# A change to a kernel

A Trainium2 kernel in Tile. Each change is traced through the code before it is run; then its result is given, and at the end why.

## The kernel

This version passes the check below. Parts that the changes do not touch are left out, as marked.

~~~python
from contextlib import ExitStack
import numpy as np
import concourse.bass as bass
import concourse.tile as tile
from concourse import mybir
from concourse.masks import make_identity
from concourse._compat import with_exitstack
F32 = mybir.dt.float32
I32 = mybir.dt.int32
U32 = mybir.dt.uint32
AF = mybir.ActivationFunctionType
ALU = mybir.AluOpType
AX = mybir.AxisListType
P = 128
B, T, D = 8, 256, 128
NT = B * T
NG = 4
GT = NT // NG
HT = NT // 2
TILE, BLOCK = 64, 8
NEG = -1.0e30
class Lane:
    def __init__(self, tc, ctx, i):
        self.i = i
        self.small = ctx.enter_context(tc.tile_pool(name=f"small{i}", bufs=3))
        self.x = ctx.enter_context(tc.tile_pool(name=f"x{i}", bufs=2))
        self.ps = ctx.enter_context(tc.tile_pool(name=f"ps_{i}", bufs=2, space=bass.MemoryType.PSUM))
        self.work = None
@with_exitstack
def tile_post_ln_blocks(ctx: ExitStack, tc: tile.TileContext, I, out: bass.AP):
    nc = tc.nc
    V, S, G, PE = nc.vector, nc.scalar, nc.gpsimd, nc.tensor
    const = ctx.enter_context(tc.tile_pool(name="const", bufs=1))
    xtp = ctx.enter_context(tc.tile_pool(name="xtp", bufs=4))
    lanes = [Lane(tc, ctx, i) for i in range(2)]
    dram = ctx.enter_context(tc.tile_pool(name="dram", bufs=1, space=bass.MemoryType.DRAM))
    def bank(pool):
        return pool.tile([P, 512], F32, tag=pool.name, name=pool.name)
    def quarters(t):
        return t.rearrange("p (a b) -> p a b", b=P)
    def load(pool, key, tag=None):
        ap = I[key]
        t = pool.tile(list(ap.shape), F32, tag=tag or key, name=tag or key)
        nc.sync.dma_start(out=t, in_=ap)
        return t
    def load_row(pool, key):
        n = I[key].shape[1]
        t = pool.tile([P, n], F32, tag=key, name=key)
        nc.sync.dma_start(out=t, in_=I[key].partition_broadcast(P))
# ... lines 50 to 67 stand in the diff
        for j in range(4):
# ... lines 69 to 75 stand in the diff
    def transpose4(src, pool):
        ps = quarters(bank(pool))
        for j in range(4):
            PE.transpose(ps[:, j, :], src[:, j, :], ident)
        return ps
    x, xT = [None] * NG, [None] * NG
    acc = [None] * NG
    def tokens(ln, src, tag="x"):
        t = ln.x.tile([P, 4, D], F32, tag=tag, name=tag)
        normalize(ln, t, src)
        return t
    def transposed(ln, src, pool, tag, bufs=None):
        t = pool.tile([P, GT], F32, tag=tag, name=tag, bufs=bufs)
# ... lines 89 to 92 left out
        xT[g] = transposed(ln, x[g], xtp, "xT")
# ... lines 94 to 97 left out
        xT[g] = transposed(ln, x[g], ln.x, "xi", 1)
    def l0_attn(x):
        TB = 16
        cols = [slice(32 * c, 32 * c + 32) for c in range(4)]
        low, high = slice(0, 64), slice(64, 128)
        with ExitStack() as es:
            wp = es.enter_context(tc.tile_pool(name="l0w", bufs=1))
            wk = es.enter_context(tc.tile_pool(name="l0k", bufs=2))
# ... lines 106 to 124 left out
            for g in range(NG):
# ... lines 126 to 134 left out
                for h in range(2):
                    i = 2 * g + h
                    src = ps[:, 2 * h : 2 * h + 2, :].rearrange("p a (b u) -> p (a b) u", u=2)
                    for u in range(2):
                        for e in range(2):
                            S.activation(
                                xd[:, :, u, e, i], src[:, :, u], AF.Copy,
                                scale=normd[:, 2 * u + e : 2 * u + e + 1],
                            )
                    V.tensor_scalar(xnT[:, :, :, i], src, normw, None, ALU.mult)
            ps_m = es.enter_context(tc.tile_pool(name="ps_s", bufs=4, space=bass.MemoryType.PSUM))
# ... lines 146 to 203 left out
            for g in range(NG):
                xb = wk.tile([P, 4, D], F32, tag="sq", name="xb")
# ... lines 206 to 220 left out
    def l0_experts(half):
# ... lines 222 to 225 left out
        def down(w, h, g, begin, end):
            PE.matmul(acc[g], lhsT=w, rhs=h, start=begin, stop=end, skip_group_check=True)
        for u in range(units):
            c = u % chunk
            if c == 0:
# ... lines 231 to 233 left out
                wd = mp.tile([P, chunk, P], F32, tag="wd", name="wd")
# ... lines 235 to 239 left out
            for i, g in enumerate(half):
                pu = bank(ps_m)
                PE.matmul(pu, lhsT=wu[:, c, :], rhs=xT[g], start=True, stop=True)
                h = mp.tile([P, GT], F32, tag="h", name="h", bufs=4)
                S.activation(h, pu, AF.Gelu)
                V.tensor_tensor(h, h, bc[:, i * GT : (i + 1) * GT], ALU.mult)
                todo.append((wd[:, c, :], h, g, u == 0, u == units - 1))
                if len(todo) > 2:
                    down(*todo.pop(0))
        while todo:
            down(*todo.pop(0))
    def to_dram(ln, g, comb_d, cg, n):
        ps = bank(ln.ps)
        for j in range(4):
            PE.transpose(ps[:n, j * P : (j + 1) * P], cg[:, j, :], ident)
        ct = ln.route.tile([P, GT], F32, tag="ct", name="ct")[:n]
# ... lines 256 to 274 stand in the diff
            if h == 0:
                PE.matmul(ps[:, 1, :], lhsT=ones[:, :P], rhs=sel[:, 0, :], start=False, stop=True, skip_group_check=True)
            else:
                PE.matmul(ps, lhsT=ones[:, :P], rhs=sums[:, :2, :], start=False, stop=True, skip_group_check=True)
            S.copy(rk[:, 2 * h : 2 * h + 2, :], ps)
        pc = bank(ln.ps)[:, :n]
        PE.matmul(pc, lhsT=ones[:, :P], rhs=sums[:, 2, :], start=True, stop=True)
        cnt = pp.tile([P, 160], F32, tag=f"cnt{g % 2}", name="cnt")[:, :n]
        V.tensor_copy(cnt, pc)
        upto[g], count[g] = rk, cnt
    def plan(half, r):
        n = r.n
# ... lines 287 to 321 stand in the diff
            V.max(out=p8[:, j, :], in_=at[:, j, :])
        p, q, rw = (ln.pick.tile([P, 4, k], U32, tag=f"pl{i}_{k}", name=f"pl{i}") for i in range(3))
        V.tensor_scalar(p, p8[:, :, :k], -1.0, None, ALU.add)
        V.tensor_scalar(rw, p, P - 1, 2, ALU.bitwise_and, ALU.logical_shift_left)
        V.tensor_scalar(q, p, 7, 3, ALU.logical_shift_right, ALU.bitwise_and)
        V.tensor_tensor(rw, rw, q, ALU.bitwise_or)
        V.tensor_scalar(p, p, 0xFFFFFFFF - (TILE * BLOCK - 1), None, ALU.bitwise_and)
        V.tensor_tensor(rw, rw, p, ALU.bitwise_or)
        row[g] = rw
        for j in range(4):
            for c in range(k):
                i = G.indirect_dma_start(
# ... lines 334 to 342 left out
        for j in range(4):
            for c in range(k):
                V.scalar_tensor_tensor(
                    junk, at[:, j, :], p8[:, j, c : c + 1], weight[g][:, j, :], ALU.is_equal, ALU.mult,
                    accum_out=w8[:, j, c : c + 1],
                )
        share[g] = w8
        wg, wu, wd = r.shared
# ... lines 351 to 356 left out
        py = quarters(bank(ln.ps))
        for j in range(4):
            PE.matmul(py[:, j, :], lhsT=h_[:, j * P : (j + 1) * P], rhs=wd, start=True, stop=True)
# ... lines 360 to 362 left out
    def silu2(pool, m, ps, w, src):
        ps = ps[:m]
        PE.matmul(ps, lhsT=w, rhs=src, start=True, stop=True)
        t = pool.tile([P, GT], F32, tag="sh", name="sh", bufs=1)[:m]
        S.activation(t, ps, AF.Tanh, scale=0.5)
        V.scalar_tensor_tensor(t, t, 1.0, ps, ALU.add, ALU.mult)
# ... lines 369 to 378 stand in the diff
                tc.add_manual_dep(
# ... lines 380 to 425 stand in the diff
            got = gp.tile([P, 8, D], F32, tag="got", name="got")
            for c in range(r.k):
                G.indirect_dma_start(
                    got[:, c, :], None, made[g // 2][: r.places, :], bass.IndirectOffsetOnAxis(row[g][:, j, c : c + 1], 0)
                )
# ... lines 431 to 435 left out
        xT[g] = transposed(ln, x[g], ln.x, "xi", 1)
    def top_k(ln, dst, vals, work, n, k):
        m8 = ln.small.tile([P, 8], F32, tag="m8", name="m8")
        w2 = ln.route.tile([P, 168], F32, tag="m_rep", name="m_rep", bufs=2)[:, : n + 8 - k]
        V.max(out=m8, in_=work)
        if k < 8:
            V.memset(m8[:, k:], NEG)
        V.match_replace(out=w2, in_to_replace=m8, in_values=work, imm_value=2.0 * NEG)
# ... lines 444 to 446 left out
        ps = bank(ln.ps)[:, : 4 * n].rearrange("p (a b) -> p a b", b=n)
# ... lines 448 to 451 left out
        return ln.route.tile([P, 56], F32, tag=tag, name=tag)[:, : 4 * n].rearrange("p (a b) -> p a b", b=n)
    def parts(ln, tag, *sizes):
        t = ln.work.tile([P, sum(4 * n for n in sizes)], F32, tag=tag, name=tag)
        at, out = 0, []
        for n in sizes:
            out.append(t[:, at : at + 4 * n].rearrange("p (a b) -> p a b", b=n))
            at += 4 * n
        return out
# ... lines 460 to 468 left out
    def l0_route(ln, g):
        lg, sel, ex = route_tile(ln, 14, "r1"), route_tile(ln, 8, "r2"), route_tile(ln, 8, "r3")
        ps = logits_of(ln, g, router0, 8)
# ... lines 472 to 480 left out
    def l1_route(ln, g):
        sc, ms, sel = parts(ln, "at", 64, 66, 64)
        S.activation(sc, logits_of(ln, g, routed1.router, 64), AF.Sigmoid)
        V.tensor_tensor(sc, sc, bias1.unsqueeze(1).to_broadcast([P, 4, 64]), ALU.add)
        gs = ln.small.tile([P, 4, 12], F32, tag="gs", name="gs")
# ... lines 486 to 503 left out
    def l2_route(ln, g):
        pr, sel, rk = parts(ln, "zb", 160, 160, 160)
# ... lines 506 to 521 left out
    def l1_attn(es):
        H, L = 16, 64
        sc = 1.0 / np.sqrt(8.0)
        wp = es.enter_context(tc.tile_pool(name="a1w", bufs=1))
        for ln in lanes:
            ln.work = es.enter_context(tc.tile_pool(name=f"a1k{ln.i}", bufs=1))
        wkT, wksT, wvT, wgT, wpT, qblk = (
            load(wp, "A1_" + k) for k in ("wk", "wks", "wv", "wg", "wp", "q")
        )
        cos, sin, cmask, bmask = (load(wp, "A1_" + k) for k in ("cos", "sin", "cmask", "bmask"))
        def run(ln, g):
            wk = ln.work
            kT = wk.tile([P, 4, L], F32, tag="kT", name="kT")
# ... lines 535 to 541 stand in the diff
            t = wk.tile([P, 4, L], F32, tag="rope", name="rope")
            for h in range(2):
# ... lines 544 to 550 stand in the diff
                    pv[:, h, :], lhsT=xa[:, 2 * h : 2 * h + 2, :].rearrange("p a b -> p (a b)"), rhs=wvT,
                    start=True, stop=True,
                )
            S.copy(vs, pv[:, :2, :])
            for jj in range(4):
                ps = bank(ln.ps).rearrange("p (j a c) -> p j a c", j=2, c=L)
                for j in range(2):
                    PE.matmul(ps[:, j], lhsT=qblk[:, 2 * jj + j, :], rhs=kT, start=True, stop=True)
                ps = ps.rearrange("p j a c -> p (j a) c")
                s = wk.tile([P, 8, L], F32, tag="s", name="s", bufs=2)
                V.scalar_tensor_tensor(
                    s, ps, sc, cmask.unsqueeze(1).to_broadcast([P, 8, L]), ALU.mult, ALU.add
# ... lines 563 to 569 stand in the diff
                V.reciprocal(z, z)
                V.tensor_tensor(s, s, bc_last(z, L), ALU.mult)
                pt = transpose4(s.rearrange("p (a n) c -> p a (n c)", n=2), ln.ps)
                S.copy(
                    pT[:, :, 2 * jj : 2 * jj + 2, :].rearrange("p b j c -> p j b c"),
                    pt.rearrange("p (j b) c -> p j b c", j=2),
                )
            xb = wk.tile([P, 4, D], F32, tag="xb", name="xb")
            wT = wk.tile([P, GT], F32, tag="wT", name="wT")
            for b in range(2):
                at = wk.tile([P, 8, D], F32, tag="at", name="at")
# ... lines 581 to 586 left out
                for h in range(2):
                    i = 2 * b + h
                    gs = wk.tile([P, H, L], F32, tag="gs", name="gs", bufs=2)
                    m = ln.small.tile([P, H], F32, tag="gm", name="gm")
                    for q in range(2):
                        pg = bank(ln.ps).rearrange("p (h l) -> p h l", l=L)
                        PE.matmul(
                            pg, lhsT=xT[g][:, i * P : (i + 1) * P],
                            rhs=wgT[:, q * 512 : (q + 1) * 512], start=True, stop=True,
                        )
                        mq = m[:, 8 * q : 8 * q + 8]
                        V.tensor_reduce(mq, pg, AX.X, ALU.max)
                        V.tensor_tensor(gs[:, 8 * q : 8 * q + 8, :], pg, bc_last(mq, L), ALU.subtract)
                    S.activation(gs, gs, AF.Exp, scale=sc)
# ... lines 601 to 607 stand in the diff
                        )
                        S.copy(gT[:, 4 * q : 4 * q + 4, h * P : (h + 1) * P], pt)
                pw = bank(ln.ps)[:, :T]
                for j in range(8):
                    PE.matmul(pw, lhsT=at[:, j, :], rhs=gT[:, j, :], start=(j == 0), stop=(j == 7))
                S.copy(wT[:, b * T : (b + 1) * T], pw)
            po = quarters(bank(ln.ps))
            for j in range(4):
                PE.matmul(po[:, j, :], lhsT=wT[:, j * P : (j + 1) * P], rhs=wpT, start=True, stop=True)
            V.tensor_tensor(xb, po, x[g], ALU.add)
            mixed(ln, g, xb)
        return run
    def l2_attn(es):
        H, DK, DV = 4, 32, 64
        wp = es.enter_context(tc.tile_pool(name="a2w", bufs=1))
# ... lines 623 to 629 stand in the diff
            qT = wk.tile([P, GT], F32, tag="qT", name="qT")
            kT = wk.tile([P, GT], F32, tag="kT", name="kT")
            z = small.tile([P, 4, H], F32, tag="z", name="z")
            V.tensor_tensor(
                z, logits_of(ln, g, wgk, H), bgk.unsqueeze(1).to_broadcast([P, 4, H]), ALU.add
            )
            e = small.tile([P, 4, H], F32, tag="e", name="e")
            S.activation(e, z, AF.Abs)
            S.activation(e, e, AF.Exp, scale=-1.0)
            S.activation(e, e, AF.Ln, bias=1.0)
            V.tensor_scalar(z, z, 0.0, None, ALU.min)
# ... lines 641 to 647 stand in the diff
                PE.matmul(pc[:, 2 * b + 1, :], lhsT=tri[:, P:], rhs=z[:, 2 * b, :], start=True, stop=False)
                PE.matmul(pc[:, 2 * b + 1, :], lhsT=tri[:, :P], rhs=z[:, 2 * b + 1, :], start=False, stop=True)
            ncum = small.tile([P, 4, H], F32, tag="ncum", name="ncum")
            V.tensor_scalar(ncum, pc, -1.0, None, ALU.mult)
            for w, t, f in ((wq, qT, DK**-0.5), (wkk, kT, 1.0)):
                ps = bank(ln.ps)
                PE.matmul(ps, lhsT=w, rhs=xT[g], start=True, stop=True)
                S.activation(t, ps, AF.Copy, scale=f)
            vs = wk.tile([P, 4, H * DV], F32, tag="vs", name="vs")
            gw = wk.tile([P, 4, H, DV], F32, tag="gw", name="gw")
            for j in range(4):
# ... lines 659 to 669 stand in the diff
                c0, c1 = b * T, b * T + P
                decs = []
                for h in range(H):
                    pd = bank(ln.ps)
                    PE.matmul(pd[:, :T], lhsT=zb[:, 2 * b, h, :], rhs=tri, start=True, stop=False)
                    PE.matmul(pd[:, P:T], lhsT=zb[:, 2 * b + 1, h, :], rhs=tri[:, :P], start=False, stop=True)
# ... lines 676 to 688 left out
                    decs.append(dec)
                po = bank(ln.ps)
                for h, dec in enumerate(decs):
                    hv = slice(h * DV, (h + 1) * DV)
                    o0, o1 = po[:, h * DV : (h + 1) * DV], po[:, 256 + h * DV : 256 + (h + 1) * DV]
# ... lines 694 to 696 left out
                o = wk.tile([P, 8, DV], F32, tag="o", name="o", bufs=2)
                po = po.rearrange("p (a d) -> p a d", d=DV)
                S.activation(o, po, AF.Square)
                ms = small.tile([P, 8], F32, tag="ms", name="ms")
# ... lines 701 to 709 stand in the diff
            py = quarters(bank(ln.ps))
            for b in range(2):
                for t in range(2):
                    for k in range(2):
                        PE.matmul(
                            py[:, 2 * b + t, :], lhsT=oTs[b][:, 2 * t + k, :], rhs=wo[:, k, :],
                            start=(k == 0), stop=(k == 1),
                        )
            V.tensor_tensor(xb, py, x[g], ALU.add)
            mixed(ln, g, xb)
        return run
    def l3_attn(es):
        H, DH, DEPTH = 8, 16, 6
        wp = es.enter_context(tc.tile_pool(name="a3w", bufs=1))
        ww = es.enter_context(tc.tile_pool(name="a3l", bufs=2))
        for ln in lanes:
            ln.work = es.enter_context(tc.tile_pool(name=f"a3k{ln.i}", bufs=1))
        lnp = {k: load(wp, "A3_" + k) for k in ("ln1_w", "ln1_b", "ln2_w", "ln2_b")}
        hmask = load(wp, "A3_hmask")
        bo = load_row(wp, "A3_bo")
        def normed(ln, src, k, i):
# ... lines 731 to 739 stand in the diff
            wk, small = ln.work, ln.small
            nT = normed(ln, y, "ln1", i)
            qs = wk.tile([P, 4 * H, DH], F32, tag="qs", name="qs")
            vs = wk.tile([P, 4, D], F32, tag="vs", name="vs")
            for hf in range(2):
                ps = bank(ln.ps).rearrange("p (s j d) -> p s j d", s=2, j=2)
                for j in range(2):
                    c = (2 * hf + j) * P
                    PE.matmul(ps[:, :, j, :], lhsT=nT[:, c : c + P], rhs=wqv, start=True, stop=True)
                qp = ps[:, 0, :, :].rearrange("p j (h d) -> p (j h) d", d=DH)
                qh = qs[:, 2 * H * hf : 2 * H * (hf + 1), :]
                m = small.tile([P, 2 * H], F32, tag="qm", name="qm")
                V.tensor_reduce(m, qp, AX.X, ALU.max)
                V.tensor_tensor(qh, qp, bc_last(m, DH), ALU.subtract)
                S.copy(vs[:, 2 * hf : 2 * hf + 2, :], ps[:, 1, :, :])
            S.activation(qs, qs, AF.Exp)
# ... lines 756 to 762 stand in the diff
            nm = small.tile([P, 2], F32, tag="nm", name="nm")
            kz = small.tile([P, 2], F32, tag="kz", name="kz")
            V.tensor_reduce(nm, pk.rearrange("p (b t) -> p b t", b=2), AX.X, ALU.max, negate=True)
            for b in range(2):
                S.activation(
                    ek[:, b, :], pk[:, b * T : (b + 1) * T], AF.Exp, bias=nm[:, b : b + 1],
                    accum_out=kz[:, b : b + 1],
# ... lines 770 to 772 left out
            S.copy(ks, transpose4(ek.rearrange("p b (t c) -> p (b t) c", c=P), ln.ps))
            qT = wk.tile([P, GT], F32, tag="qT", name="qT")
# ... lines 775 to 789 left out
                )
            aT = wk.tile([P, GT], F32, tag="aT", name="aT")
            S.copy(aT, pa)
            po = quarters(bank(ln.ps))
# ... lines 794 to 810 stand in the diff
                    PE.matmul(
                        po[:, j, :], lhsT=hT[:, f, j * P : (j + 1) * P], rhs=w2[:, f, :],
                        start=(f == 0), stop=(f == 3),
                    )
            y2 = wk.tile([P, 4, D], F32, tag="y2", name="y2")
            V.tensor_tensor(y2, po, y1, ALU.add)
            return y2
        def run(half):
            y = {g: x[g] for g in half}
            for i in range(DEPTH):
                w = [load(ww, f"A3_{k}{i}", tag=k) for k in ("wqv", "wk", "wo", "w1", "w2")]
                for g in half:
                    y[g] = layer(lanes[g % 2], y[g], i, *w)
            for g in half:
                ln = lanes[g % 2]
                xb = ln.work.tile([P, 4, D], F32, tag="zn", name="xb")
# ... lines 827 to 829 left out
    def l3_ffn(es):
        H, DH, SEG = 8, 16, 64
        width = [D >> e for e in range(4)]
        sc = D**-0.5
        wp = es.enter_context(tc.tile_pool(name="f3w", bufs=1))
        wq, wkk, wv, wo, nw, nb, qb, kb = (
# ... lines 836 to 838 left out
        for ln in lanes:
# ... lines 840 to 843 left out
        ob = wp.tile([P, 2, D], F32, tag="ob", name="ob")
        G.memset(ob, 0.0)
        for e in range(4):
            nc.sync.dma_start(
                out=ob[(e % 2) * SEG : (e % 2 + 1) * SEG, e // 2, : width[e]],
                in_=I["F3_ob"][:, : width[e]].partition_broadcast(SEG),
            )
        def run(ln, g, banks):
            wk = ln.work
            turn = [0]
            def score():
                turn[0] += 1
                return bank(banks[turn[0] % len(banks)])
# ... lines 857 to 863 stand in the diff
            for w, bias, t in ((wq, qb, q), (wkk, kb, k)):
                for r in range(2):
                    ps = score().rearrange("p (b e c) -> p b e c", b=2, e=4)
                    for e in range(4):
                        m = width[e]
                        PE.matmul(ps[:, :, e, :], lhsT=w[:m, r, :], rhs=nT[:m, :, e, :], start=True, stop=True)
                    S.activation(
                        t[:, r, :], ps.rearrange("p b e c -> p (b e c)"), AF.Identity, bias=bias[:, r : r + 1]
                    )
            pv = quarters(bank(ln.ps))
# ... lines 874 to 886 left out
            at = wk.tile([P, 4, D], F32, tag="qs", name="at")
            for b in range(2):
# ... lines 889 to 903 left out
                for r in range(2):
# ... lines 905 to 914 left out
                    po = bank(ln.ps)[:, :T]
# ... lines 916 to 934 left out
            xb = wk.tile([P, 4, D], F32, tag="y1", name="xb")
            for t in range(2):
# ... lines 937 to 942 left out
                for s in range(2):
                    m, sp = width[2 * t + s], slice(s * SEG, (s + 1) * SEG)
# ... lines 945 to 950 left out
    first, second = (0, 1), (2, 3)
    def stage(shut, run, route, half, r):
        for g in half:
            ln = lanes[g % 2]
# ... lines 955 to 957 left out
        plan(half, r)
    def gather1(ln, g):
        gather(ln, g, routed1)
    def gather2(ln, g):
        gather(ln, g, routed2)
    with ExitStack() as moe:
        mw = moe.enter_context(tc.tile_pool(name="moe_s", bufs=1, side="right"))
# ... lines 965 to 970 stand in the diff
            xp = es.enter_context(tc.tile_pool(name="x0", bufs=NG))
            for g in range(NG):
                x0.append(xp.tile([P, 4, D], F32, tag="x0", name="x0"))
                nc.sync.dma_start(
                    out=x0[g], in_=I["x"][g * GT : (g + 1) * GT, :].rearrange("(j p) d -> p j d", p=P)
                )
            router0, upper = load(mw, "F0_router"), load(mw, "upper")
# ... lines 978 to 1001 stand in the diff
        with ExitStack():
            for ln in lanes:
                ln.route = rs.enter_context(tc.tile_pool(name=f"route{ln.i}", bufs=1, side="right"))
            es = rs.enter_context(ExitStack())
            with ExitStack() as dense:
                mp = dense.enter_context(tc.tile_pool(name="moe", bufs=2, side="right"))
                for g in range(NG):
                    l0_route(lanes[g % 2], g)
                l0_experts(first)
                run = l1_attn(es)
                stage(close, run, l1_route, first, routed1)
                l0_experts(second)
            sp = moe.enter_context(tc.tile_pool(name="sp", bufs=2, side="right"))
# ... lines 1015 to 1031 left out
    last = l3_ffn(ctx)
# ... lines 1033 to 1035 left out
    more = [ctx.enter_context(tc.tile_pool(name=f"ps_x{i}", bufs=2, space=bass.MemoryType.PSUM)) for i in range(2)]
    for g in second:
        last(lanes[g % 2], g, [lanes[g % 2].ps, more[g % 2]])
def _layout(d):
# ... lines 1040 to 1047 left out
    zb = np.zeros((16, 8, 2, 8, 64), f)
# ... lines 1049 to 1077 left out
    o["A1_q"] = z.reshape(P, 8, P)
    inv = f(1.0) / f(10000.0) ** (np.arange(0, 8, 2, dtype=f) / f(8))
    pos = (128 * np.arange(2)[:, None] + np.arange(64)[None]).astype(f)
    ang = pos[None] * inv[(np.arange(P) % 8) // 2][:, None, None]
    o["A1_cos"] = np.cos(ang).astype(f)
    o["A1_sin"] = (np.sin(ang) * np.where(np.arange(P) % 2, 1, -1)[:, None, None]).astype(f)
    lat = np.arange(P)
    o["A1_cmask"] = np.where(np.arange(64)[None] <= lat[:, None] % 64, 0, NEG).astype(f)
    o["A1_bmask"] = (
        (2 * np.arange(8)[None, :, None] + lat[:, None, None] // 64) == lat[None, None, :] // 8
# ... lines 1088 to 1108 stand in the diff
    o["A2_mask"] = np.where(later, 0, NEG).astype(f)
    for k in ("ln1_w", "ln1_b", "ln2_w", "ln2_b"):
        o["A3_" + k] = a["L3_attn_" + k].T
    o["A3_bo"] = a["L3_attn_bo"].reshape(1, -1)
    o["A3_hmask"] = (lat[:, None] // 16 == lat[None] // 16).astype(f)
    for i in range(6):
        o[f"A3_wqv{i}"] = np.concatenate([a["L3_attn_wq"][i], a["L3_attn_wv"][i]], 1)
        for k in ("wk", "wo", "w1"):
            o[f"A3_{k}{i}"] = a["L3_attn_" + k][i]
        o[f"A3_w2{i}"] = rows_of(a["L3_attn_w2"][i])
    def spread(w):
        z = np.zeros(w.shape[:-1] + (2, 4, 32), w.dtype)
# ... lines 1121 to 1146 left out
~~~

## The check

Each version is built for the chip and then run in the instruction-level simulator with its race detector on. The run must end, and the outputs must be finite and agree with the reference within bounds. A version can fail by a data race, a semaphore race, a deadlock, NaN or inf, wrong values, a read of memory that it has not written, or a refusal by the build. The simulator fills memory that was never written with NaN and refuses most reads of bytes that still belong to an earlier tile. Tile gives a tile its slot at its first write; tiles of one tag take their slots in the order in which the code first writes them, while other ready work may be reordered; a deadlock over slots is found when the kernel is built. The race detector takes semaphore waits and drains, with what follows from them, as order. Queue order serves between TensorE's matmuls and transposes, except in the row-tile case below; on another engine it does not order a compute instruction's write after an earlier compute instruction's read, whatever the distance. It also counts as data races, when nothing orders them, two engines on one PSUM bank and 32-partition quadrant, reads included; two matmuls from different row tiles of one tiling mode into one bank and quadrant; and two Pool instructions in which different Q7 cores both read or both write the same 16 partitions, the cores being counted from each operand's start partition. A wait on an engine's compute instruction covers its earlier compute instructions. Most reads of SBUF or PSUM bytes last written under another tensor's name are refused, padding included.

## Change 1, to the kernel above

~~~diff
--- before.py
+++ after.py
@@ -50,18 +50,29 @@
         return t
     ident = const.tile([P, P], F32, tag="ident", name="ident")
     make_identity(nc, ident)
-    nhalf = const.tile([P, 16], F32, tag="nhalf", name="nhalf")
-    G.memset(nhalf, -0.5)
+    magic = const.tile([P, 16], U32, tag="magic", name="magic")
+    V.memset(magic, 0x5F3759E0)
     ones = const.tile([P, 160], F32, tag="ones", name="ones")
     V.memset(ones, 1.0)
     def bc_last(ap, n):
         return ap.unsqueeze(len(ap.shape)).to_broadcast(list(ap.shape) + [n])
     def inv_sqrt(ln, var, n, eps, scale=1.0):
-        t = ln.small.tile([P, n], F32, tag="rs_t", name="rs_t")
-        r = ln.small.tile([P, n], F32, tag="rs_r", name="rs_r")
-        V.tensor_scalar(t, var, scale, eps, ALU.mult, ALU.add)
-        G.tensor_tensor(out=r, in0=t, in1=nhalf[:, :n], op=ALU.pow)
-        return r
+        def t(tag, dt=F32):
+            return ln.small.tile([P, n], dt, tag=f"{tag}{n}", name=tag)
+        v, i, y, a, b = t("rs_v"), t("rs_i", U32), t("rs_y"), t("rs_a"), t("rs_b")
+        V.tensor_scalar(v, var, scale, eps, ALU.mult, ALU.add)
+        V.tensor_scalar(i, v.bitcast(U32), 1, 0xFFFFFFFF, ALU.logical_shift_right, ALU.bitwise_xor)
+        V.tensor_tensor(i, i, magic[:, :n], ALU.add)
+        g = i.bitcast(F32)
+        V.tensor_tensor(a, g, g, ALU.mult)
+        V.scalar_tensor_tensor(a, a, -1.0, v, ALU.mult, ALU.mult)
+        V.tensor_scalar(b, a, 0.375, 0.875, ALU.mult, ALU.add)
+        V.scalar_tensor_tensor(b, a, 1.0, b, ALU.add, ALU.mult)
+        V.scalar_tensor_tensor(y, b, 1.0, g, ALU.add, ALU.mult)
+        V.tensor_tensor(a, y, y, ALU.mult)
+        V.scalar_tensor_tensor(a, a, -0.5, v, ALU.mult, ALU.mult)
+        V.scalar_tensor_tensor(y, a, 1.5, y, ALU.add, ALU.mult)
+        return y
     def normalize(ln, dst, src, eps=1e-5):
         st = ln.small.tile([P, 4, 6], F32, tag="bn_st", name="bn_st")
         mv = ln.small.tile([P, 4, 2], F32, tag="bn_mv", name="bn_mv")
@@ -69,7 +80,13 @@
             V.bn_stats(st[:, j, :], src[:, j, :])
             V.bn_aggr(mv[:, j, :], st[:, j, :])
         r = inv_sqrt(ln, mv[:, :, 1], 4, eps)
-        for j in range(4):
+        off = ln.small.tile([P, 2], F32, tag="bn_off", name="bn_off")
+        V.scalar_tensor_tensor(off, mv[:, 2:, 0], -1.0, r[:, 2:], ALU.mult, ALU.mult)
+        for j in range(2):
+            S.activation(
+                dst[:, 2 + j, :], src[:, 2 + j, :], AF.Identity, bias=off[:, j : j + 1], scale=r[:, 2 + j : 3 + j]
+            )
+        for j in range(2):
             V.tensor_scalar(
                 dst[:, j, :], src[:, j, :], mv[:, j, 0:1], r[:, j : j + 1], ALU.subtract, ALU.mult
             )
@@ -256,19 +273,20 @@
         S.copy(ct, ps[:n])
         nc.sync.dma_start(out=comb_d[g // 2][:, (g % 2) * GT : (g % 2 + 1) * GT], in_=ct)
     class Routed:
-        def __init__(self, n, k, gated, keys, router, shared):
-            self.n, self.k, self.gated, self.keys = n, k, gated, keys
+        def __init__(self, name, n, k, gated, router, shared):
+            self.name, self.n, self.k, self.gated = name, n, k, gated
             self.router, self.shared = router, shared
-            self.blocks = -(-(HT * k // TILE + n) // BLOCK)
+            self.first = n // BLOCK
+            self.blocks = self.first + HT * k // TILE // BLOCK
             self.places = self.blocks * BLOCK * TILE
     chosen, upto, count, weight = [None] * NG, [None] * NG, [None] * NG, [None] * NG
     row, share = [None] * NG, [None] * NG
     placing, owner = [[], []], [None, None]
     def ranks(ln, g, sel, cg, rk, sums, n):
         chosen[g], weight[g] = sel, cg
-        G.tensor_tensor(out=sums[:, 0, :], in0=sel[:, 0, :], in1=sel[:, 1, :], op=ALU.add)
+        V.tensor_tensor(sums[:, 0, :], sel[:, 0, :], sel[:, 1, :], ALU.add)
         for j in range(2):
-            G.tensor_tensor(out=sums[:, j + 1, :], in0=sums[:, j, :], in1=sel[:, j + 2, :], op=ALU.add)
+            V.tensor_tensor(sums[:, j + 1, :], sums[:, j, :], sel[:, j + 2, :], ALU.add)
         for h in range(2):
             ps = bank(ln.ps)[:, : 2 * n].rearrange("p (a b) -> p a b", b=n)
             PE.matmul(ps, lhsT=upper, rhs=sel[:, 2 * h : 2 * h + 2, :], start=True, stop=False, skip_group_check=True)
@@ -287,35 +305,39 @@
         def t(tag, dt=F32):
             return pp.tile([P, 160], dt, tag=tag, name=tag)[:, :n]
         c0, c1 = (count[g] for g in half)
-        total, whole, size, end, begin, begin1 = t("total"), t("whole", U32), t("size"), t("end"), t("begin"), t("begin1")
-        V.tensor_tensor(total, c0, c1, ALU.add)
-        V.tensor_scalar(whole, total, TILE - 1.0, None, ALU.add)
+        whole, size, end, jump = t("whole", U32), t("size"), t("end"), t("jump")
+        V.tensor_tensor(size, c0, c1, ALU.add)
+        V.tensor_scalar(size, size, TILE - 1.0, TILE - 1.0, ALU.add, ALU.max)
+        V.tensor_copy(whole, size)
         V.tensor_scalar(whole, whole, 0xFFFFFFFF - (TILE - 1), None, ALU.bitwise_and)
-        V.tensor_copy(size, whole)
+        V.tensor_scalar(size, whole, -float(TILE), 0.0, ALU.add, ALU.max)
         V.tensor_tensor_scan(end, ones[:, :n], size, 0.0, ALU.mult, ALU.add)
-        V.tensor_tensor(begin, end, size, ALU.subtract)
-        V.tensor_tensor(begin1, begin, c0, ALU.add)
-        tiles = r.blocks * BLOCK
-        cols = -(-tiles // P)
-        et = pp.tile([P, 3], F32, tag="et", name="et")
-        for c in range(cols):
-            V.scalar_tensor_tensor(
-                total, end, tile_at[:, c : c + 1], ones[:, :n], ALU.is_le, ALU.mult, accum_out=et[:, c : c + 1]
-            )
-        ei = pp.tile([P, 3], I32, tag="ei", name="ei")
-        V.tensor_scalar(ei[:, :cols], et[:, :cols], n - 1.0, None, ALU.min)
+        et = pp.tile([P, 1], F32, tag="et", name="et")
+        own = pp.tile([P, 160], F32, tag="own_c", name="own_c")[:, :n]
+        V.scalar_tensor_tensor(own, end, tile_at, ones[:, :n], ALU.is_le, ALU.mult, accum_out=et)
+        ei = pp.tile([P, 1], I32, tag="ei", name="ei")
+        V.tensor_scalar(ei, et, n - 1.0, None, ALU.min)
         ed = owner_d[half[0] // 2]
-        nc.sync.dma_start(out=ed.rearrange("o (c p) -> p (o c)", p=P)[:, :cols], in_=ei[:, :cols])
-        own = pp.tile([1, 3 * P], I32, tag="own", name="own", bufs=2)
-        nc.sync.dma_start(out=own[:, : cols * P], in_=ed[:, : cols * P])
+        nc.sync.dma_start(out=ed.rearrange("o p -> p o"), in_=ei)
+        own = pp.tile([1, P], I32, tag="own", name="own", bufs=2)
+        nc.sync.dma_start(out=own, in_=ed)
         owner[half[0] // 2] = own
+        V.tensor_tensor(end, end, size, ALU.subtract)
+        V.scalar_tensor_tensor(jump, end, TILE * (n - 1.0), first_at[:, :n], ALU.add, ALU.subtract)
         placing[half[0] // 2] = []
-        for g, b in zip(half, (begin, begin1)):
-            place(lanes[g % 2], g, r, b)
-    def place(ln, g, r, begin):
+        for g, c in zip(half, (None, c0)):
+            place(lanes[g % 2], g, r, c, jump)
+    def place(ln, g, r, before, jump):
         n, k, h = r.n, r.k, g // 2
         at = upto[g]
-        V.tensor_tensor(at, at, begin.unsqueeze(1).to_broadcast([P, 4, n]), ALU.add)
+        if before is not None:
+            V.tensor_tensor(at, at, before.unsqueeze(1).to_broadcast([P, 4, n]), ALU.add)
+        far = parts(ln, r.spare, n)[0]
+        V.scalar_tensor_tensor(
+            far, at, float(TILE), jump.unsqueeze(1).to_broadcast([P, 4, n]), ALU.is_gt, ALU.mult
+        )
+        V.tensor_tensor(at, at, first_at[:, :n].unsqueeze(1).to_broadcast([P, 4, n]), ALU.add)
+        V.tensor_tensor(at, at, far, ALU.add)
         V.tensor_tensor(at, at, chosen[g], ALU.mult)
         p8 = ln.pick.tile([P, 4, 8], F32, tag="p8", name="p8")
         for j in range(4):
@@ -369,10 +391,12 @@
         return t
     def routed_experts(half, r):
         hf = half[0] // 2
-        gk, dk = r.keys
         wide = 2 if r.gated else 1
+        n = wide * TILE
+        numbers = []
         for blk in range(r.blocks):
             rows = slice(blk * BLOCK * TILE, (blk + 1) * BLOCK * TILE)
+            own = blk < r.first
             xb = sp.tile([P, 4, D], F32, tag="xb", name="xb", bufs=3)
             ld = nc.sync.dma_start(out=xb, in_=placed[hf][rows, :].rearrange("(p c) d -> p c d", c=4)).ins
             for i in placing[hf]:
@@ -380,46 +404,68 @@
                     ld, i.name, mybir.DependencyInfo(mybir.DependencyClass.Sync, mybir.DependencyReason.DATA),
                     reason="rows of the block",
                 )
-            wg = sp.tile([P, BLOCK, 2 * TILE], F32, tag="wg", name="wg")[:, :, : wide * TILE]
-            wd = sp.tile([P, BLOCK // 2, D], F32, tag="wd", name="wd")
-            for i in range(BLOCK):
-                e = nc.sync.value_load(
-                    owner[hf][0:1, blk * BLOCK + i : blk * BLOCK + i + 1], min_val=0, max_val=r.n - 1
-                )
-                nc.sync.dma_start(out=wg[:, i, :], in_=I[gk][bass.ds(e, 1), :, :].rearrange("e p n -> p (e n)"))
-                lo = (i % 2) * TILE
-                nc.sync.dma_start(
-                    out=wd[lo : lo + TILE, i // 2, :], in_=I[dk][bass.ds(e, 1), :, :].rearrange("e p n -> p (e n)")
-                )
+            w = sp.tile([P, BLOCK * 3 * TILE], F32, tag="w", name="w")
+            if own:
+                es = slice(blk * BLOCK, (blk + 1) * BLOCK)
+                wg = w[:, : BLOCK * n].rearrange("p (i c) -> p i c", c=n)
+                wd = w[:, BLOCK * n : BLOCK * (n + TILE)].rearrange("p (i c) -> p i c", c=D)
+                nc.sync.dma_start(out=wg, in_=I[r.name + "_wg"][:, es, :])
+                nc.sync.dma_start(out=wd, in_=I[r.name + "_wd"][:, es.start // 2 : es.stop // 2, :])
+            else:
+                wt = w[:, : BLOCK * (n + TILE)].rearrange("p (i c) -> p i c", c=n + TILE)
+                if not numbers:
+                    at = (blk - r.first) * BLOCK
+                    numbers = list(nc.values_load_multi_w_load_instructions(
+                        owner[hf][0:1, at : at + BLOCK], engines=(mybir.EngineType.SP,),
+                        min_val=0, max_val=r.n - 1,
+                        skip_runtime_bounds_check_because="a count of experts, at most the last one",
+                    )[1])
+                for i in range(BLOCK):
+                    e = numbers.pop(0)
+                    nc.sync.dma_start(
+                        out=wt[:, i, :], in_=I[r.name + "_w"][bass.ds(e, 1), :, :].rearrange("e p n -> p (e n)")
+                    )
+                wg, wd = wt[:, :, :n], wt[:, :, n:]
+            xg = sp.tile([P, GT], F32, tag="xg", name="xg")
             pt = transpose4(xb, ps_m)
-            xg = sp.tile([P, GT], F32, tag="xg", name="xg")
-            S.copy(quarters(xg), pt)
-            pg = bank(ps_m).rearrange("p (u a b) -> p u a b", u=2, b=TILE)
+            if r.gated:
+                S.copy(quarters(xg), pt)
+            else:
+                V.tensor_copy(quarters(xg), pt)
+            m = GT // 2 if own else GT
+            h = sp.tile([P, GT], F32, tag="h", name="h")[:, :m]
+            pgs = []
             for u in range(wide):
+                pg = bank(ps_m)[:, :m].rearrange("p (a b) -> p a b", b=TILE)
                 for i in range(BLOCK):
-                    lo = (i % 2) * TILE
-                    PE.matmul(
-                        pg[lo : lo + TILE, u, i // 2, :], lhsT=wg[:, i, u * TILE : (u + 1) * TILE],
-                        rhs=xg[:, i * TILE : (i + 1) * TILE], start=True, stop=True,
-                    )
-            h = sp.tile([P, BLOCK // 2, TILE], F32, tag="h", name="h")
-            S.activation(h, pg[:, 0], AF.Tanh, scale=0.5)
-            V.scalar_tensor_tensor(h, h, 1.0, pg[:, 0], ALU.add, ALU.mult)
+                    for half_ in (i % 2,) if own else range(2):
+                        PE.matmul(
+                            pg[half_ * TILE : (half_ + 1) * TILE, i // 2 if own else i, :],
+                            lhsT=wg[:, i, u * TILE : (u + 1) * TILE],
+                            rhs=xg[:, i * TILE : (i + 1) * TILE], start=True, stop=True,
+                        )
+                pgs.append(pg.rearrange("p a b -> p (a b)"))
+            S.activation(h, pgs[0], AF.Tanh, scale=0.5)
+            V.scalar_tensor_tensor(h, h, 1.0, pgs[0], ALU.add, ALU.mult)
             if r.gated:
-                V.tensor_tensor(h, h, pg[:, 1], ALU.mult)
+                V.tensor_tensor(h, h, pgs[1], ALU.mult)
+            h = h.rearrange("p (a b) -> p a b", b=TILE)
             po = quarters(bank(ps_m))
-            for i in range(BLOCK):
-                lo = (i % 2) * TILE
-                PE.matmul(
-                    po[lo : lo + TILE, i // 2, :], lhsT=h[lo : lo + TILE, i // 2, :], rhs=wd[lo : lo + TILE, i // 2, :],
-                    start=True, stop=True,
-                )
+            for i in range(0, BLOCK, 2):
+                for a in range(2):
+                    for b in (0, 1):
+                        k = slice(a * TILE, (a + 1) * TILE)
+                        if own and a != b:
+                            continue
+                        cols = slice(0, D) if own else k
+                        PE.matmul(
+                            po[b * TILE : (b + 1) * TILE, i // 2, cols],
+                            lhsT=h[k, i // 2 if own else i + b, :], rhs=wd[k, i // 2 if own else i + b, :],
+                            start=True, stop=True,
+                        )
             ob = sp.tile([P, 4, D], F32, tag="ob", name="ob")
-            if r.gated:
-                S.copy(ob, po)
-            else:
-                V.tensor_copy(ob, po)
-            nc.sync.dma_start(out=made[hf][rows, :].rearrange("(p c) d -> p c d", c=4), in_=ob)
+            S.copy(ob, po)
+            S.dma_start(out=made[hf][rows, :].rearrange("(p c) d -> p c d", c=4), in_=ob)
     def gather(ln, g, r):
         y = x[g]
         for j in range(4):
@@ -535,7 +581,7 @@
             vs = wk.tile([P, 2, D], F32, tag="vs", name="vs")
             pT = wk.tile([P, 2, 8, P], F32, tag="pT", name="pT")
             xa = wk.tile([P, 4, L], F32, tag="xa", name="xa")
-            G.tensor_copy(xa, quarters(xT[g])[:, :, :L])
+            S.copy(xa, quarters(xT[g])[:, :, :L])
             pk, pr = (bank(ln.ps)[:, : 4 * L].rearrange("p (a b) -> p a b", b=L) for _ in range(2))
             PE.matmul(pk, lhsT=wkT, rhs=xa, start=True, stop=True)
             PE.matmul(pr, lhsT=wksT, rhs=xa, start=True, stop=True)
@@ -544,7 +590,7 @@
                 k2 = kT[:, 2 * h : 2 * h + 2, :]
                 V.tensor_tensor(k2, pk[:, 2 * h : 2 * h + 2, :], cos, ALU.mult)
                 V.tensor_tensor(t[:, 2 * h : 2 * h + 2, :], pr[:, 2 * h : 2 * h + 2, :], sin, ALU.mult)
-                G.tensor_tensor(out=k2, in0=k2, in1=t[:, 2 * h : 2 * h + 2, :], op=ALU.add)
+                V.tensor_tensor(k2, k2, t[:, 2 * h : 2 * h + 2, :], ALU.add)
             pv = quarters(bank(ln.ps))
             for h in range(2):
                 PE.matmul(
@@ -563,7 +609,7 @@
                 )
                 m = ln.small.tile([P, 8], F32, tag="m", name="m")
                 V.tensor_reduce(m, s, AX.X, ALU.max)
-                G.tensor_tensor(out=s, in0=s, in1=bc_last(m, L), op=ALU.subtract)
+                V.tensor_tensor(s, s, bc_last(m, L), ALU.subtract)
                 S.activation(s, s, AF.Exp)
                 z = ln.small.tile([P, 8], F32, tag="z", name="z")
                 V.tensor_reduce(z, s, AX.X, ALU.add)
@@ -601,7 +647,7 @@
                     z = ln.small.tile([P, H], F32, tag="gz", name="gz")
                     V.tensor_reduce(z, gs, AX.X, ALU.add)
                     V.reciprocal(z, z)
-                    G.tensor_tensor(out=gs, in0=gs, in1=bc_last(z, L), op=ALU.mult)
+                    V.tensor_tensor(gs, gs, bc_last(z, L), ALU.mult)
                     for q in range(2):
                         pt = transpose4(
                             gs[:, 8 * q : 8 * q + 8, :].rearrange("p (j h) l -> p j (h l)", h=2), ln.ps
@@ -623,7 +669,8 @@
         for ln in lanes:
             ln.work = es.enter_context(tc.tile_pool(name=f"a2k{ln.i}", bufs=1))
         wq, wkk, wvg, wgk, wo = (load(wp, "A2_" + k) for k in ("wq", "wk", "wvg", "wgk", "wo"))
-        bgk, gnorm = load_row(wp, "A2_bgk"), load_row(wp, "A2_gnorm")
+        bgk, gnorm = load_row(wp, "A2_bgk"), load(wp, "A2_gnorm")
+        V.tensor_scalar(wo, wo, gnorm, 0.5, ALU.mult, ALU.mult)
         tri, cmask = load(wp, "A2_tri"), load(wp, "A2_mask")
         def run(ln, g):
             wk, small = ln.work, ln.small
@@ -641,7 +688,7 @@
             V.tensor_tensor(z, z, e, ALU.subtract)
             V.tensor_scalar(z, z, 1.0 / 16.0, None, ALU.mult)
             zb = wk.tile([P, 4, H, P], F32, tag="zb", name="zb")
-            G.tensor_copy(zb, bc_last(z, P))
+            S.copy(zb, bc_last(z, P))
             pc = bank(ln.ps)[:, : 4 * H].rearrange("p (a b) -> p a b", b=H)
             for b in range(2):
                 PE.matmul(pc[:, 2 * b, :], lhsT=tri[:, :P], rhs=z[:, 2 * b, :], start=True, stop=True)
@@ -659,11 +706,9 @@
                 ps = bank(ln.ps)
                 PE.matmul(ps, lhsT=xT[g][:, j * P : (j + 1) * P], rhs=wvg, start=True, stop=True)
                 V.tensor_copy(vs[:, j, :], ps[:, :256])
-                S.activation(gw[:, j, :, :], ps[:, 256:].rearrange("p (h d) -> p h d", d=DV), AF.Silu)
-                G.tensor_tensor(
-                    out=gw[:, j, :, :], in0=gw[:, j, :, :],
-                    in1=gnorm.unsqueeze(1).to_broadcast([P, H, DV]), op=ALU.mult,
-                )
+                pg = ps[:, 256:].rearrange("p (h d) -> p h d", d=DV)
+                S.activation(gw[:, j, :, :], pg, AF.Tanh, scale=0.5)
+                V.scalar_tensor_tensor(gw[:, j, :, :], gw[:, j, :, :], 1.0, pg, ALU.add, ALU.mult)
             xb = wk.tile([P, 4, D], F32, tag="xb", name="xb")
             oTs = []
             for b in range(2):
@@ -701,9 +746,7 @@
                 V.tensor_reduce(ms, o, AX.X, ALU.add)
                 r = inv_sqrt(ln, ms, 8, 1e-5, 1.0 / DV)
                 V.tensor_tensor(o, po, bc_last(r, DV), ALU.mult)
-                G.tensor_tensor(
-                    out=o, in0=o, in1=gw[:, 2 * b : 2 * b + 2, :, :].rearrange("p a h d -> p (a h) d"), op=ALU.mult
-                )
+                V.tensor_tensor(o, o, gw[:, 2 * b : 2 * b + 2, :, :].rearrange("p a h d -> p (a h) d"), ALU.mult)
                 oT = wk.tile([P, 4, P], F32, tag="oT", name="oT", bufs=2)
                 S.copy(oT, transpose4(o.rearrange("p (k h) d -> p k (h d)", h=2), ln.ps))
                 oTs.append(oT)
@@ -731,9 +774,9 @@
             zn = ln.work.tile([P, 4, D], F32, tag="zn", name="zn")
             normalize(ln, zn, src)
             t = ln.work.tile([P, GT], F32, tag="nT", name="nT")
-            V.tensor_scalar(
-                quarters(t), transpose4(zn, ln.ps), lnp[k + "_w"][:, i : i + 1], lnp[k + "_b"][:, i : i + 1],
-                ALU.mult, ALU.add,
+            S.activation(
+                quarters(t), transpose4(zn, ln.ps), AF.Identity,
+                bias=lnp[k + "_b"][:, i : i + 1], scale=lnp[k + "_w"][:, i : i + 1],
             )
             return t
         def layer(ln, y, i, wqv, wkk, wo, w1, w2):
@@ -756,7 +799,7 @@
             z = small.tile([P, 4 * H], F32, tag="qz", name="qz")
             V.tensor_reduce(z, qs, AX.X, ALU.add)
             V.reciprocal(z, z)
-            G.tensor_tensor(out=qs, in0=qs, in1=bc_last(z, DH), op=ALU.mult)
+            V.tensor_tensor(qs, qs, bc_last(z, DH), ALU.mult)
             pk = bank(ln.ps)
             PE.matmul(pk, lhsT=wkk, rhs=nT, start=True, stop=True)
             ek = wk.tile([P, 2, T], F32, tag="ek", name="ek")
@@ -794,17 +837,14 @@
             for j in range(4):
                 PE.matmul(po[:, j, :], lhsT=aT[:, j * P : (j + 1) * P], rhs=wo, start=True, stop=True)
             y1 = wk.tile([P, 4, D], F32, tag="y1", name="y1")
-            G.tensor_tensor(
-                out=y1, in0=y, in1=bo[:, i * D : (i + 1) * D].unsqueeze(1).to_broadcast([P, 4, D]), op=ALU.add
-            )
+            V.tensor_tensor(y1, y, bo[:, i * D : (i + 1) * D].unsqueeze(1).to_broadcast([P, 4, D]), ALU.add)
             V.tensor_tensor(y1, po, y1, ALU.add)
             nT = normed(ln, y1, "ln2", i)
             hT = wk.tile([P, 4, GT], F32, tag="hT", name="hT")
             for f in range(4):
                 ph = bank(ln.ps)
                 PE.matmul(ph, lhsT=w1[:, f * P : (f + 1) * P], rhs=nT, start=True, stop=True)
-                S.activation(hT[:, f, :], ph, AF.Copy, scale=0.01)
-                V.tensor_tensor(hT[:, f, :], ph, hT[:, f, :], ALU.max)
+                S.activation(hT[:, f, :], ph, AF.Prelu, alpha=0.01)
             po = quarters(bank(ln.ps))
             for j in range(4):
                 for f in range(4):
@@ -857,7 +897,7 @@
             zn = wk.tile([P, 4, D], F32, tag="zn", name="zn")
             normalize(ln, zn, x[g])
             nT = wk.tile([P, GT], F32, tag="nT", name="nT")
-            V.tensor_scalar(nT, transpose4(zn, ln.ps).rearrange("p j c -> p (j c)"), nw, nb, ALU.mult, ALU.add)
+            S.activation(quarters(nT), transpose4(zn, ln.ps), AF.Identity, bias=nb, scale=nw)
             nT = nT.rearrange("p (b e c) -> p b e c", b=2, e=4)
             qk = wk.tile([P, 2, 2, GT], F32, tag="hT", name="qk")
             q, k = qk[:, 0], qk[:, 1]
@@ -965,6 +1005,8 @@
         pp = moe.enter_context(tc.tile_pool(name="plan", bufs=1, side="right"))
         for ln in lanes:
             ln.pick = moe.enter_context(tc.tile_pool(name=f"pick{ln.i}", bufs=2, side="right"))
+        first_at = mw.tile([P, 160], F32, tag="first_at", name="first_at")
+        G.iota(first_at, pattern=[[TILE, 160]], base=0, channel_multiplier=0, allow_small_or_imprecise_dtypes=True)
         comb0 = [dram.tile([8, HT], F32, tag=f"comb0{h}", name=f"comb0{h}") for h in range(2)]
         x0 = []
         with ExitStack() as es:
@@ -978,24 +1020,26 @@
             tile_at = load(mw, "tile_at")
             bias1, bias2 = load_row(mw, "F1_gate_bias"), load_row(mw, "F2_bias")
             routed1 = Routed(
-                64, 6, True, ("F1_wg", "F1_wd"), load(mw, "F1_gate_w"),
+                "F1", 64, 6, True, load(mw, "F1_gate_w"),
                 tuple(load(mw, k) for k in ("F1_sg", "F1_su", "F1_sd")),
             )
             routed2 = Routed(
-                160, 8, False, ("F2_wg", "F2_wd"), load(mw, "F2_router"),
+                "F2", 160, 8, False, load(mw, "F2_router"),
                 (load(mw, "F2_sg"), None, load(mw, "F2_sd")),
             )
+            routed1.spare, routed2.spare = "xb", "gw"
             l0_attn(x0)
         places = max(routed1.places, routed2.places)
         placed = [dram.tile([places, D], F32, tag=f"placed{h}", name=f"placed{h}") for h in range(2)]
         made = [dram.tile([places, D], F32, tag=f"made{h}", name=f"made{h}") for h in range(2)]
-        owner_d = [dram.tile([1, 3 * P], I32, tag=f"owner{h}", name=f"owner{h}") for h in range(2)]
-        zero = mw.tile([P, 4 * D], F32, tag="zero", name="zero")
+        owner_d = [dram.tile([1, P], I32, tag=f"owner{h}", name=f"owner{h}") for h in range(2)]
+        zero = mw.tile([P, D], F32, tag="zero", name="zero")
         V.memset(zero, 0.0)
         for h in range(2):
             for b in range(places // (4 * P)):
                 nc.sync.dma_start(
-                    out=placed[h][b * 4 * P : (b + 1) * 4 * P, :].rearrange("(p c) d -> p (c d)", c=4), in_=zero
+                    out=placed[h][b * 4 * P : (b + 1) * 4 * P, :].rearrange("(p c) d -> p c d", c=4),
+                    in_=zero.unsqueeze(1).to_broadcast([P, 4, D]),
                 )
         ps_m = moe.enter_context(tc.tile_pool(name="ps_m", bufs=4, space=bass.MemoryType.PSUM))
         rs = moe
@@ -1088,21 +1132,25 @@
     ).astype(f)
     o["F1_gate_w"] = a["L1_ffn_gate_w"].T
     o["F1_gate_bias"] = a["L1_ffn_gate_bias"].reshape(1, 64)
-    o["F1_wg"] = np.concatenate([a["L1_ffn_eg_w"], a["L1_ffn_eu_w"]], 1).transpose(0, 2, 1)
-    o["F1_wd"] = a["L1_ffn_ed_w"].transpose(0, 2, 1)
+    def tiled(name, gates, down):
+        w = np.concatenate(gates, 1).transpose(0, 2, 1)
+        d = down.transpose(0, 2, 1)
+        o[name + "_wg"] = w.transpose(1, 0, 2)
+        o[name + "_wd"] = d.reshape(-1, P, D).transpose(1, 0, 2)
+        o[name + "_w"] = np.concatenate([w, d.reshape(-1, 64, 2, 64).transpose(0, 2, 1, 3).reshape(-1, P, 64)], 2)
+    tiled("F1", [a["L1_ffn_eg_w"], a["L1_ffn_eu_w"]], a["L1_ffn_ed_w"])
+    tiled("F2", [a["L2_ffn_w_gate"]], a["L2_ffn_w_down"])
     o["F1_sg"], o["F1_su"], o["F1_sd"] = (a[f"L1_ffn_{k}_w"].T for k in ("sg", "su", "sd"))
     o["F2_router"] = a["L2_ffn_router_w"].T
     o["F2_bias"] = a["L2_ffn_expert_bias"].reshape(1, 160)
-    o["F2_wg"] = a["L2_ffn_w_gate"].transpose(0, 2, 1)
-    o["F2_wd"] = a["L2_ffn_w_down"].transpose(0, 2, 1)
     o["F2_sg"] = a["L2_ffn_w_gate_shared"].T
     o["F2_sd"] = a["L2_ffn_w_down_shared"].T
     o["upper"] = np.triu(np.ones((P, P), f))
-    o["tile_at"] = (TILE * np.arange(3 * P, dtype=f)).reshape(3, P).T
+    o["tile_at"] = (TILE * np.arange(P, dtype=f)).reshape(P, 1)
     o["A2_wq"], o["A2_wk"], o["A2_wgk"] = (a["L2_attn_" + k] for k in ("Wq", "Wk", "Wgk"))
     o["A2_wvg"] = np.concatenate([a["L2_attn_Wv"], a["L2_attn_Wg"]], 1)
     o["A2_bgk"] = a["L2_attn_bgk"].reshape(1, 4)
-    o["A2_gnorm"] = a["L2_attn_gnorm_w"].reshape(1, 64)
+    o["A2_gnorm"] = np.tile(a["L2_attn_gnorm_w"], 2).reshape(P, 1)
     o["A2_wo"] = rows_of(a["L2_attn_Wo"])
     later = np.arange(T)[None] >= np.arange(P)[:, None]
     o["A2_tri"] = later.astype(f)
~~~

### Trace

1. Hunks in order.
- `inv_sqrt`: Pool `pow` becomes an integer seed plus refinement on VectorE; new U32 tile `magic`, tags `rs_v/i/y/a/b{n}`.
- `normalize`: columns 2 and 3 move to ScalarE with `off` and `r` as pointer operands.
- `Routed`: `first = n // BLOCK`, new `blocks`.
- `ranks`, `l1_attn`, `l2_attn`, `l3_attn`, `l3_ffn`: several ops move from Pool to V or S, or from V to S.
- `plan`/`place`: each expert owns a first tile; overflow tiles follow; `jump`, `far`, `first_at`, `owner_d` now [1, 128].
- `routed_experts`: one weight tile `w`, own and overflow blocks, new matmul slices into `pg` and `po`, store issued from S.
- `l2_attn`: `gnorm` folded into `wo`, Silu built from Tanh.
- `l3_attn`: `AF.Prelu`.
- Zero fill by a broadcast source; new layouts `_wg`, `_wd`, `_w`.

2. Seed of `inv_sqrt`, integer intent. For v = 1.0 the bits are 0x3F800000. `logical_shift_right` by 1 gives 0x1FC00000; xor with 0xFFFFFFFF gives 0xE03FFFFF = 3,762,290,687. `magic` = 0x5F3759E0 = 1,597,463,008. The sum is 5,359,753,695, above 2^32 = 4,294,967,296. Only a wrapping 32-bit add gives 1,064,786,399 = 0x3F7759DF, about 0.966, the intended seed.

3. Does `V.tensor_tensor(i, i, magic[:, :n], ALU.add)` wrap? The Trainium skill, "VectorE: DVE Perf Modes", states that the engine computes in fp32, converts integer operands, and is exact only below 2^24. The Trainium skill, "GPSIMD Engine Reference", gives the exact wrapping integer add to GPSIMD when all operands share one 32-bit integer dtype; this line runs on V. By that statement the sum would be formed as an fp32 value near 5.36e9 and written to U32, which cannot hold it. For every positive v the shifted bits are below 0x5F3759E0, so the sum always exceeds 2^32. How the out-of-range value converts, the Trainium skill does not say. Three cases:
- Saturation to 0xFFFFFFFF: `g = i.bitcast(F32)` is a NaN, which `V.tensor_tensor(a, g, g, ALU.mult)` reads.
- Result 0: g = 0, a = 0, `y = (b+1)*g` = 0, so r = 0 and every normalised value is 0: finite, wrong.
- Modular conversion: fp32 spacing is 256 below 2^32 and 512 above, so the seed is off by under 1000 of 2^23 mantissa units, about 1e-4 relative, which the refinement removes.
Two of three cases fail, and `normalize` feeds every layer.

4. Refinement, given a good seed. a = −g²v; e = a + 1; b = 0.375a + 0.875 = 0.375e + 0.5; then b = e·b, y = g(1 + 0.5e + 0.375e²). With |e| near 0.07 the error is about 0.31e³ ≈ 1e-4; the Newton line `(a + 1.5) * y` brings it to rounding level. Five tags, three slots each, no slot cycle. `off` = −mean·r, so `r·x + off` equals the old form.

5. Plan counts. Layer 1: `first` = 8, 1024·6/64/8 = 12, blocks = 20. Layer 2: `first` = 20, 1024·8/64/8 = 16, blocks = 36, places = 18432, zero fill 36 trips of 512 rows. Overflow tiles per expert are ceil(total/64) − 1 ≤ total/64, so at most 96 and 128 in all; `own` holds 128 and the last read is `at` = 120 to 128. `size`: total 0 gives max(63, 63) = 63, masked 0, size 0; total 64 gives 127, masked 64, size 0; total 65 gives 128, size 64. `ei` is clamped to n − 1.

6. Places. The old line `at + begin` followed by `p8 − 1` shows that rank is 1-based. For rank ≤ 64, place = rank + 64e. For rank > 64, place = rank + 64e + begin + 64(n−1) − 64e; rank 65, begin 0 gives 64n + 1, and minus 1 row 64n, the first overflow row. The largest value, 18432, is exact in fp32. `end` is overwritten after its read on the same engine, a tile dependency that Tile tracks. `far` takes tag `xb` (layer 1, 1 KiB) or `gw` (layer 2, 2560 bytes) in `ln.work`, is written fully before its read, and the earlier `xb` and `gw` readers lie in `run`, before `plan`. `first_at` is written by `G.iota` before any `plan`.

7. Weights. Gated: n = 128; own `wg` 1024 + `wd` columns 1024 to 1536, four groups of 128, matching `_wd[:, 4 pairs, :]`; overflow `wt` 8 × 192 = 1536. Ungated: own 512 + 512, overflow 8 × 128. `_wd` puts expert 2k on partitions 0–63 and 2k+1 on 64–127. `_w` puts output columns 0–63 on partitions 0–63 and columns 64–127 on partitions 64–127. Every slice read was written by a DMA in the same trip.

8. `pg` matmuls have K = 128, so one row tile. Own: m = 256, four groups, halves by `i % 2`, all written. Overflow: m = 512, both halves of all eight groups written, so `h` holds the same hidden values on both halves.

9. `po` matmuls, K = 64, row tile `a`, column tile `b`. Own: only (0,0) and (1,1); row tile 0 writes partitions 0–63, row tile 1 writes 64–127, different quadrants. Overflow, i = 0: (a0,b0) writes `po[0:64, 0, 0:64]`, (a0,b1) `po[64:128, 0, 0:64]`, (a1,b0) `po[0:64, 0, 64:128]` with `lhsT=h[64:128, 0]`. So row tiles 0 and 1, both 64×64 mode, write quadrants 0–1 of one bank. The Trainium skill, "PSUM — Partial Sum Buffer", states that different row tiles may not access one bank together and that two such writes into one bank and quadrant collide. Both land in the one tile `po = quarters(bank(ps_m))`, so Tile gives them queue order only, and no line between them adds a wait. The check counts this pair as a data race, first at blk = 8 of layer 1, on every schedule.

10. Remaining hunks. Silu(x) = 0.5x(1 + tanh(x/2)); the 0.5 and `gnorm` go into `wo`, whose partition is (h d) with h of 2, matching `np.tile(..., 2)`. Each new V instruction has one PSUM input. Prelu with 0.01 equals max(x, 0.01x). The zero fill repeats only its source. The register loads for `numbers` are eight per overflow block; their builder is not printed.

11. Weighing. Two faults. The seed add of step 3 comes first, in the earliest `inv_sqrt`, and most likely gives NaN or zeros, depending on a conversion that is not stated. The collision of step 9 is certain from the printed lines once an overflow block runs. If the seed is NaN, the run is likely to stop or be marked well before block 8. If it is zero or modular, the race is reported first. A fault certain on every schedule ranks above one that hangs on an unstated conversion: the forecast is the row-tile race on `po`, with NaN a close second.

Verdict before the run: it fails with a data race (chance of passing: 2 in 100).

### Result

The version failed with a data race.

~~~text
PsumBankConflict: PSUM bank conflict (core 0): PE WRITE(ps_m_8902) and the earlier PE WRITE(ps_m_8902) both use PSUM bank 4, partitions 0-31, and nothing orders them: the earlier instruction is PE instruction #5677 and engine PE is only synchronized with PE instructions through #5670. PSUM collision: two Tensor Engine matmuls from different row tiles (stationary operands at SBUF partitions 0 and 64, tiling mode 64x64) write the same PSUM bank quadrant (partitions 0-63 and 0-63) without ordering. The PE array runs different row tiles of one tiling mode concurrently; on trn2 this is NRT error 1004 (PSUM_COLLISION) at 4 or more fp32 columns per matmul and silently wrong sums at 1-2 columns.
Prior Instruction I-8903 :  PE Matmult wait:S[DVE_49]>=955 out=[dt.float32@ps_m_8902_set:[[512, 64], [1, 64]]] in=[dt.float32@w_8831_set+128:[[1536, 64], [1, 64]], dt.float32@h_8864_set:[[512, 64], [1, 64]]] start_tensor_calc=True stop_tensor_calc=True tile_size=(64, 64) tile_position=(0, 0) 
Current Instruction I-8905 :  PE Matmult out=[dt.float32@ps_m_8902_set+64:[[512, 64], [1, 64]]] in=[dt.float32@w_8831_set+98432:[[1536, 64], [1, 64]], dt.float32@h_8864_set+32768:[[512, 64], [1, 64]]] start_tensor_calc=True stop_tensor_calc=True tile_size=(64, 64) tile_position=(64, 0) 
~~~

## Trying a fix

Step 9 found this fault: I-8903 at `tile_position=(0, 0)` is (a0,b0), and I-8905 at (64, 0) is (a1,b0), 64 columns further into bank 4. Here the row tiles of an overflow block get separate banks, because Tile adds no wait between TensorE writes into one tile.

~~~diff
--- before.py
+++ after.py
@@ -451,5 +451,5 @@
                 V.tensor_tensor(h, h, pgs[1], ALU.mult)
             h = h.rearrange("p (a b) -> p a b", b=TILE)
-            po = quarters(bank(ps_m))
+            pos = [quarters(bank(ps_m)) for _ in range(1 if own else 2)]
             for i in range(0, BLOCK, 2):
                 for a in range(2):
@@ -460,10 +460,13 @@
                         cols = slice(0, D) if own else k
                         PE.matmul(
-                            po[b * TILE : (b + 1) * TILE, i // 2, cols],
+                            pos[a % len(pos)][b * TILE : (b + 1) * TILE, i // 2, cols],
                             lhsT=h[k, i // 2 if own else i + b, :], rhs=wd[k, i // 2 if own else i + b, :],
                             start=True, stop=True,
                         )
             ob = sp.tile([P, 4, D], F32, tag="ob", name="ob")
-            S.copy(ob, po)
+            part = D // len(pos)
+            for a, po in enumerate(pos):
+                cols = slice(a * part, (a + 1) * part)
+                S.copy(ob[:, :, cols], po[:, :, cols])
             S.dma_start(out=made[hf][rows, :].rearrange("(p c) d -> p c d", c=4), in_=ob)
     def gather(ln, g, r):
~~~

Each overflow row tile now writes its own bank, and each copy reads only written columns. Own blocks keep one bank with disjoint quadrants. A gated overflow block takes five `ps_m` tiles in turn from four slots, but `pt` is released before the second output tile needs a slot, so no cycle arises. PSUM stays at eight banks. The main remaining risk is the seed add of step 3, which the race may have hidden. Chance of passing: 74 in 100.

The patched version stopped with an error in the simulator.

~~~text
NotImplementedError: the simulator doesn't model ACTIVATE function Prelu
~~~

### A second try, on top of the first

The run shows no bank conflict any more; the first fault is gone, and another one that it hid now shows. The message names no tile or instruction, only the function `Prelu`. In the printed code it stands once, in `layer` of `l3_attn`: `S.activation(hT[:, f, :], ph, AF.Prelu, alpha=0.01)`. Change 1 put it there in place of a scaled copy and a maximum. The algebra of step 10, that slope 0.01 equals max(x, 0.01x), holds, but the simulator cannot evaluate the instruction. A repair has to compute that maximum with functions that the check runs. The two earlier lines do so: `AF.Copy` writes 0.01x to `hT`, and VectorE takes the larger of it and `ph`, its only PSUM input. Only that line is undone.

~~~diff
--- before.py
+++ after.py
@@ -848,5 +848,6 @@
                 ph = bank(ln.ps)
                 PE.matmul(ph, lhsT=w1[:, f * P : (f + 1) * P], rhs=nT, start=True, stop=True)
-                S.activation(hT[:, f, :], ph, AF.Prelu, alpha=0.01)
+                S.activation(hT[:, f, :], ph, AF.Copy, scale=0.01)
+                V.tensor_tensor(hT[:, f, :], ph, hT[:, f, :], ALU.max)
             po = quarters(bank(ln.ps))
             for j in range(4):
~~~

Both restored lines passed in the kernel before the change, and the remaining printed activation functions are also used there. No tile or bank is added; the VectorE read waits for the ScalarE write of `hT`, which also keeps the two engines apart on the bank of `ph`. What remains is a fault later than this stop, or wrong values at the final comparison, above all from the seed add of step 3, which no message has settled yet. Chance of passing: 80 in 100.

The patched version passed the check.

The patched version passed, not run on a chip. The patch cures the collision: each row tile of an overflow block has its own bank. It gives up a second of the four `ps_m` slots there, one copy over the whole tile, and the `AF.Prelu` part of the change. The second try only keeps the run within what the simulator models; it does not show whether `Prelu` gives right values. With the seed add, named as the remaining risk in both forecasts, left as it was, the outputs agree with the reference within bounds in the simulator.

## Why change 1 failed

The rule is the one that step 9 named and the first message confirms: different row tiles of one tiling mode must not write one bank and quadrant unordered, even at disjoint columns. Queue order does not serve there. Before the change, `lo` chose both the operand and the output partitions, so each row tile kept its own quadrants; own blocks keep that through `if own and a != b: continue`. On a chip these 64-column writes, where they overlap, would raise error 1004.

The second fault has another rule: the check runs each version in the simulator, so an activation function without a model there stops the run, however right its algebra. The scaled copy and the maximum had kept `hT` within functions that the simulator evaluates. That stop says nothing about the function on a chip.

The trace in hindsight. Step 9 decided it, with the pair (a0,b0) and (a1,b0) in layer 1; block 8 is likely, not printed.

Step 10 settled the algebra of the `Prelu` line and did not ask whether the simulator evaluates that function; it does not, and the race hid this. Its "Each new V instruction has one PSUM input" is false as worded: the rule is at most one, and several, such as `V.tensor_tensor(s, s, bc_last(m, L), ALU.subtract)`, have none.

Step 3's three conversion cases were a guess. Step 11's "most likely gives NaN or zeros" is false for the simulator: the patched version passed with the same add. That add on a chip stays open. The register loads rested on an unprinted builder.

To carry over. When a change adds matmuls with K of 64 or less whose operands lie in different row tiles, as at partitions 0 and 64 here, list each one's row tile, output bank and output partitions: two row tiles of one tiling mode that write the same bank and quadrant can collide even at disjoint columns, unless a wait that covers the earlier one or an explicit drain lies between them. A live PSUM tile for each keeps their banks apart. When it brings in a new activation function, ask also whether the simulator evaluates it.
